# A change to a kernel

A Trainium2 kernel in raw Bass. Each change is traced through the code before it is run; then its result is given, and at the end why.

## The inputs

From the reference program:

~~~python
kernel_name = 'mk_seq_preln_d1_jaxref_r4_61c83c'
_drawn_inputs = setup_inputs
def setup_inputs(seed: int=0):
    np.random.seed(seed)
    _w = jnp.asarray
    def _L0_attn_setup():
        import jax, jax.numpy as jnp
        import numpy as np
        D_MODEL = 256
        N_HEADS = 16
        D_HEAD = D_MODEL // N_HEADS
        B, T = (2, 512)
        EPS = 1e-05
        key = jax.random.key(seed)
        ks = jax.random.split(key, 5)
        s = 1.0 / np.sqrt(D_MODEL)
        return {'x': jax.random.normal(ks[0], (B, T, D_MODEL), dtype=jnp.float32), 'W_q': jax.random.normal(ks[1], (D_MODEL, D_MODEL), dtype=jnp.float32) * s, 'W_k': jax.random.normal(ks[2], (D_MODEL, D_MODEL), dtype=jnp.float32) * s, 'W_v': jax.random.normal(ks[3], (D_MODEL, D_MODEL), dtype=jnp.float32) * s, 'W_o': jax.random.normal(ks[4], (D_MODEL, D_MODEL), dtype=jnp.float32) * s, 'gn_weight': jnp.ones((D_MODEL,), dtype=jnp.float32), 'gn_bias': jnp.zeros((D_MODEL,), dtype=jnp.float32)}
    _L0_attn_in = _L0_attn_setup()
    def _L0_ffn_setup():
        import jax, jax.numpy as jnp
        import numpy as np
        E = 8
        TOPK = 2
        PRIME = 11
        HASH_OFF = 7919
        N_SHARED = 1
        key = jax.random.key(seed)
        ks = jax.random.split(key, 8)
        B, T, C, Hs, Hr = (4, 2048, 256, 512, 256)
        sc = lambda k, shape, fan: jax.random.normal(k, shape, jnp.float32) * fan ** (-0.5)
        return {'x': jax.random.normal(ks[0], (B, T, C), jnp.float32), 't_emb': jax.random.normal(ks[1], (B, C), jnp.float32), 'sw1': sc(ks[2], (C, Hs), C), 'sb1': jnp.zeros((Hs,), jnp.float32), 'sw3': sc(ks[3], (C, Hs), C), 'sb3': jnp.zeros((Hs,), jnp.float32), 'sw2': sc(ks[4], (Hs, C), Hs), 'sb2': jnp.zeros((C,), jnp.float32), 'w1': sc(ks[5], (E, C, Hr), C), 'b1': jnp.zeros((E, Hr), jnp.float32), 'w2': sc(ks[6], (E, Hr, C), Hr), 'b2': jnp.zeros((E, C), jnp.float32)}
    _L0_ffn_in = _L0_ffn_setup()
    _d = {'L0_attn_x': _L0_attn_in['x'], 'L0_attn_W_q': _L0_attn_in['W_q'], 'L0_attn_W_k': _L0_attn_in['W_k'], 'L0_attn_W_v': _L0_attn_in['W_v'], 'L0_attn_W_o': _L0_attn_in['W_o'], 'L0_attn_gn_weight': _L0_attn_in['gn_weight'], 'L0_attn_gn_bias': _L0_attn_in['gn_bias'], 'L0_ffn_t_emb': _L0_ffn_in['t_emb'], 'L0_ffn_sw1': _L0_ffn_in['sw1'], 'L0_ffn_sb1': _L0_ffn_in['sb1'], 'L0_ffn_sw3': _L0_ffn_in['sw3'], 'L0_ffn_sb3': _L0_ffn_in['sb3'], 'L0_ffn_sw2': _L0_ffn_in['sw2'], 'L0_ffn_sb2': _L0_ffn_in['sb2'], 'L0_ffn_w1': _L0_ffn_in['w1'], 'L0_ffn_b1': _L0_ffn_in['b1'], 'L0_ffn_w2': _L0_ffn_in['w2'], 'L0_ffn_b2': _L0_ffn_in['b2']}
    _x0 = _d['L0_attn_x']
    _d['L0_attn_x'] = jax.random.normal(jax.random.fold_in(jax.random.key(seed), 1), (4, 1024, 256), dtype=_x0.dtype)
    del _x0
    return _d
def setup_inputs(seed=0):
    import zlib
    import numpy as np
    out = dict(_drawn_inputs(seed))
    spreads = {'L0_attn_gn_weight': (1.0, 0.2),
     'L0_attn_gn_bias': (0.0, 0.1),
     'L0_ffn_sb1': (0.0, 0.375),
     'L0_ffn_sb3': (0.0, 0.393),
     'L0_ffn_sb2': (0.0, 0.1),
     'L0_ffn_b1': (0.0, 0.503),
     'L0_ffn_b2': (0.0, 0.341)}
    factors = {}
    for name, (base, spread) in spreads.items():
        noise = np.random.default_rng([zlib.crc32(name.encode()), seed]).standard_normal(out[name].shape)
        drawn = base * np.exp(spread * noise) if base else spread * noise
        out[name] = jnp.asarray(drawn.astype(out[name].dtype))
    for name, factor in factors.items():
        out[name] = (out[name] * factor).astype(out[name].dtype)
    return out
~~~

## The kernel

This version passes the check below. Parts that the changes do not touch are left out, as marked.

~~~python
import itertools
from contextlib import ExitStack
import concourse.bass as bass
from concourse import mybir
F32 = mybir.dt.float32
F32R = mybir.dt.float32r
ALU = mybir.AluOpType
ACT = mybir.ActivationFunctionType
P = 128
NBATCH, T, D = 4, 1024, 256
CB = D // P
NH, DH = 16, 16
EPS = 1e-5
SUPER = 256
NSUP = T // SUPER
PARTS = NBATCH * NSUP
TILES = SUPER // P
CH = 64
CPS = SUPER // CH
CPB = T // CH
GROUPS = NH * DH // P
PAIRS = 4
NE = 8
HS, HR = 512, 256
MS, MR = HS // P, HR // P
HALF = T // 2
WARM_UP = (5, 2)
# ... lines 28 to 33 stand in the diff
MASK_W = 3 * P + CH + 4
class SplitWeight:
    def __init__(self, nc, ctx, name, shape, lo_first=False):
        if not lo_first:
            self.hi = ctx.enter_context(nc.sbuf_tensor(name + "_hi", shape, F32R))
        with nc.sbuf_tensor(name + "_raw", shape, F32) as self.raw:
            pass
        self.lo = ctx.enter_context(nc.sbuf_tensor(name + "_lo", shape, F32R))
        if lo_first:
            self.hi = ctx.enter_context(nc.sbuf_tensor(name + "_hi", shape, F32R))
    def flat(self, part, first=0, end=None):
        a = part[:, first:end]
        return a.rearrange("p a b -> p (a b)") if len(a.shape) == 3 else a.rearrange("p a b c -> p (a b c)")
class JoinedWeight:
    def __init__(self, nc, ctx, name, shape):
        p, n, *rest = shape
        with ExitStack() as at:
            at.enter_context(nc.sbuf_tensor(name + "_before", shape, F32))
            self.raw = at.enter_context(nc.sbuf_tensor(name + "_raw", shape, F32))
        self.both = ctx.enter_context(nc.sbuf_tensor(name + "_both", [p, 2 * n, *rest], F32R))
        self.hi, self.lo = self.both[:, 0:n], self.both[:, n:2 * n]
def moe_retention(nc, xa, xs, wattn, gnw, gnb, sw1, sw3, sw2, w1, w2, sb1, sb3, b1, sb2, b2, decay, masks, out):
    bias_dram = nc.dram_tensor("bias_scratch", [NE, D], F32).ap()
    x1_dram = nc.dram_tensor("x1_scratch", [NBATCH, P, NE * D], F32).ap()
    last = NBATCH - 1
    with ExitStack() as ctx:
        def sem(name):
            return ctx.enter_context(nc.semaphore(name))
        banks = [ctx.enter_context(nc.psum_tensor(f"bank{i}", [P, 512], F32)) for i in range(8)]
        p_bank, y_bank = banks[0:4], banks[4]
        a_bank, b_bank, c_bank = banks[5:8]
        last_out_bank = (c_bank, p_bank[2], y_bank, p_bank[3])
        h1_bank, h3_bank = (a_bank, p_bank[0]), (b_bank, p_bank[1])
        t2_bank = (b_bank, a_bank, p_bank[0], p_bank[1])
        e_bank, o_bank = (p_bank[2], p_bank[3], a_bank, b_bank), (y_bank, c_bank)
        def sb(name, shape, dt=F32, stack=ctx):
            return stack.enter_context(nc.sbuf_tensor(name, shape, dt))
        sw1_split = SplitWeight(nc, ctx, "sw1", [P, CB, HS])
        sw3_split = SplitWeight(nc, ctx, "sw3", [P, CB, HS])
        sw2_split = JoinedWeight(nc, ctx, "sw2", [P, MS, D])
# ... lines 74 to 89 left out
        s1b = sb("s1b", [P, MS])
        s3b = sb("s3b", [P, MS])
        r1b = sb("r1b", [P, NE, MR])
        slot_bias = sb("slot_bias", [P, NE, D])
# ... lines 94 to 97 left out
        with ExitStack() as phase1:
# ... lines 99 to 106 left out
            state = [sb_1(f"state{i}", [P, GROUPS, CPS + 1, 32]) for i in range(2)]
            qT = [sb_1(f"qT{i}", [P, GROUPS, SUPER]) for i in range(2)]
            keo = sb_1("keo", [P, CPS, GROUPS, 2, CH])
            kexp = sb_1("kexp", [P, CPS, GROUPS * PAIRS, 32])
            vexp = [sb_1(f"vexp{i}", [P, CPS, GROUPS * PAIRS, 32]) for i in range(2)]
            pm = [sb_1(f"pm{p}", [P, CPS * GROUPS, CH]) for p in range(PAIRS)]
            yhi, ylo = [None] * 2, [None] * 2
            for i in range(2):
                yhi[i] = sb_1(f"yhi{i}", [P, GROUPS, NE, P], F32R)
                if i:
                    with nc.sbuf_tensor("slot_scratch", [P, 3, D], F32) as slot_scratch:
# ... lines 118 to 130 left out
        ghi0 = sb("ghi0", [P, MS, HALF], F32R)
        glo0 = sb("glo0", [P, MS, HALF], F32R)
        xr = sb("xr", [P, NE, D])
        ghi = [ghi0, sb("ghi1", [P, MS, HALF], F32R)]
        glo = [glo0, sb("glo1", [P, MS, HALF], F32R)]
# ... lines 136 to 138 left out
        def const(name):
            return msk[:, slice(*MASK_COLS[name])]
        def slots_of_y():
            return y_bank[:].rearrange("p (g n s) -> p g s n", g=GROUPS, s=NE)
# ... lines 143 to 158 left out
        sc_done, pm_ready, y_done, yhi_ready, ylo_ready, y_stats = (
            sem(n) for n in ("sc_done", "pm_ready", "y_done", "yhi_ready", "ylo_ready", "y_stats"))
# ... lines 161 to 167 left out
        c2_landed, bias_landed, xr_landed, stored = (sem(n) for n in ("c2_landed", "bias_landed", "xr_landed", "stored"))
        xl_landed = [sem(f"xl{i}_landed") for i in range(2)]
        bias_part, bias_stored, slots_landed = sem("bias_part"), sem("bias_stored"), sem("slots_landed")
# ... lines 171 to 176 left out
        o_half = sem("o_half")
        e_done, gelu_ready, ehi_ready, elo_ready, slot_done, biased, o_ready = (
            sem(n) for n in ("e_done", "gelu_ready", "ehi_ready", "elo_ready", "slot_done", "biased", "o_ready"))
        block = ctx.enter_context(nc.Block())
        def ffn_piece(i):
            if i < 2:
                return (sw1_split, sw3_split)[i], slice(0, CB)
            if i == 6:
                return sw2_split, slice(0, MS)
            w, n = (w1_split, i - 2) if i < 6 else (w2_split, i - 7)
            return w, slice(2 * n, 2 * n + 2)
        @block.sync
        def _(sp):
            def load_x(h):
                if h >= NSUP:
                    sp.wait_ge(t_done, h - NSUP + 1)
                sp.dma_start(xin[h % NSUP][:], xa[h]).then_inc(x_landed[h % NSUP], 16)
            def load_ffn(i, half):
                w, at = ffn_piece(i)
                n = (at.stop - at.start) // 2
                at = slice(at.start + n * half, at.start + n * (half + 1))
                src = (sw1, sw3, w1, w1, w1, w1, sw2, w2, w2, w2, w2)[i]
                sp.dma_start(w.raw[:, at], src[:, at]).then_inc(ffn_landed[i], 16)
            def slots_of(x, j):
                return x.rearrange("p (s d) -> p s d", s=NE)[:, 2 * j:2 * j + 2, :]
            def store_x1(b, j):
                sp.wait_ge(x1_ready, b * 4 + (j + 1))
                sp.dma_start(slots_of(x1_dram[b], j), xres[:, 2 * j:2 * j + 2, :]).then_inc(x1_stored[j], 16)
            def next_xres(b, j):
                if b:
                    sp.wait_ge(x1_stored[j], b * 16)
                sp.dma_start(xres[:, 2 * j:2 * j + 2, :], slots_of(xs[b], j)).then_inc(xres_landed[j], 16)
# ... lines 209 to 219 stand in the diff
            load_x(0)
            sp.dma_start(msk[:], masks).then_inc(msk_landed, 16)
            load_x(1)
            sp.dma_start(dec[:], decay).then_inc(dec_landed, 16)
            load_x(2)
            load_x(3)
            sp.dma_start(gn_w[:], gnw).then_inc(gn_landed, 16)
            sp.dma_start(gn_b[:], gnb).then_inc(gn_landed, 16)
            load_x(4)
            load_ffn(0, 0)
            load_ffn(0, 1)
            load_x(5)
            load_ffn(1, 0)
            load_ffn(1, 1)
            sp.dma_start(bias_in[:, 0, :], b2).then_inc(bias_landed, 16)
            sp.dma_start(bias_in[1:NE, 1, :], b2[0:NE - 1]).then_inc(bias_landed, 16)
            sp.dma_start(bias_in[0:1, 1, :], b2[NE - 1:NE]).then_inc(bias_landed, 16)
            sp.dma_start(bias_in[:, 2, :], sb2.partition_broadcast(NE)).then_inc(bias_landed, 16)
            sp.dma_start(wo_raw[:], wattn[:, 3]).then_inc(w_landed[3], 16)
            for dst, src in ((s1b, sb1), (s3b, sb3), (r1b, b1)):
                sp.dma_start(dst[:], src).then_inc(c2_landed, 16)
            def step(h):
                b, s = h // NSUP, h % NSUP
                sp.wait_ge(sc_done, h + 1)
# ... lines 244 to 247 left out
                if h in LOAD_STEPS:
                    load_ffn(2 + LOAD_STEPS.index(h), 0)
                sp.wait_ge(s_done, h + 1)
# ... lines 251 to 254 left out
                if h in LOAD_STEPS:
                    load_ffn(2 + LOAD_STEPS.index(h), 1)
                sp.wait_ge(y_done, h + 1)
# ... lines 258 to 262 left out
                if h == 3:
                    sp.wait_ge(bias_part, 4)
                    sp.dma_start(bias_dram, bias_in[:, 0, :]).then_inc(bias_stored, 16)
                if h == 10:
                    sp.wait_ge(bias_stored, 16)
                if h in (10, 14):
                    load_slot_bias((h - 10) // 2)
                    load_slot_bias((h - 10) // 2 + 1)
                if h + 3 <= PARTS:
                    sp.wait_ge(t_done, h + 3)
                if h + 6 < PARTS:
                    load_x(h + 6)
                if h == 11:
                    load_xl(0, 0)
                if h == 13:
                    load_xl(0, 1)
            for h in range(PARTS):
                step(h)
            sp.dma_start(xr[:], x1_dram[0]).then_inc(xr_landed, 16)
            for j in (2, 3):
                store_x1(last - 1, j)
            for j in range(4):
                next_xres(last, j)
            sp.wait_ge(t2_done, 4)
            for half in range(2):
                load_xl(1, half)
            for j in range(4):
                store_x1(last, j)
# ... lines 291 to 304 stand in the diff
            def split_product(o, w, x, first=True, last=True):
                n = len(w)
                for c in range(n):
                    for j, (l, r) in enumerate(((0, 0), (1, 0), (0, 1))):
                        mm = nc.tensor.matmul(o, w[c][l], x[c][r], start=first and c == 0 and j == 0,
                                              stop=last and c == n - 1 and j == 2)
                return mm
            def wide_product(o, x, w):
                n = len(w)
                for c in range(n):
                    hi, lo = x[c]
                    nc.tensor.matmul(o.rearrange("p (k d) -> p k d", k=2), hi, w[c], start=c == 0, stop=c == n - 1, skip_group_check=True)
                    mm = nc.tensor.matmul(o[:, 0:D], lo, w[c][:, 0, :], start=False, stop=c == n - 1, skip_group_check=True)
                return mm
            def transpose_x(h):
                pe.wait_ge(xn_ready, h + 1)
                if h:
                    pe.wait_ge(qT_ready, h)
                for c in range(CB):
                    for t in range(TILES):
                        mm = nc.tensor.transpose(b_bank[:, c * SUPER + t * P:c * SUPER + (t + 1) * P],
                                                 xin[h % NSUP][:, t, c * P:(c + 1) * P], ident)
                mm.then_inc(t_done, 1)
            def project_v(h):
# ... lines 329 to 332 left out
                for t in range(TILES):
                    w = [(xhi[:, c, t * P:(t + 1) * P], xlo[:, c, t * P:(t + 1) * P]) for c in range(CB)]
                    mm = split_product(a_bank[:, t * D:(t + 1) * D], w, [(wqkv_split.hi[:, 2, c, :], wqkv_split.lo[:, 2, c, :]) for c in range(CB)])
                mm.then_inc(v_done, 1)
            def project_channels(bank, i, done):
                x = [(xhi[:, c, :], xlo[:, c, :]) for c in range(CB)]
                for g in range(GROUPS):
                    w = [(wqkv_split.hi[:, i, c, g * P:(g + 1) * P], wqkv_split.lo[:, i, c, g * P:(g + 1) * P]) for c in range(CB)]
                    mm = split_product(bank[:, g * SUPER:(g + 1) * SUPER], w, x)
                mm.then_inc(done, 1)
# ... lines 343 to 353 left out
            def k_by_tokens(h):
                pe.wait_ge(kT_ready, h + 1)
                for t in range(TILES):
                    for g in range(GROUPS):
                        o = (t * GROUPS + g) * P
                        mm = nc.tensor.transpose(c_bank[:, o:o + P], kT[:, g, t * P:(t + 1) * P], ident)
                mm.then_inc(kt_done, 1)
            def scores(h):
# ... lines 362 to 369 left out
                    pe.wait_ge(x1_ready, (b - 1) * 4 + 2)
                elif b > 1:
                    pe.wait_ge(x1_ready, (b - 1) * 4)
                for c in range(CPS):
                    for g in range(GROUPS):
                        o = (c * GROUPS + g) * CH
                        for p in range(PAIRS):
                            at = slice(32 * p, 32 * p + 32)
                            mm = nc.tensor.matmul(p_bank[p][:, o:o + CH], keo[at, c, g, :, :],
                                                  qT[h % 2][at, g, c * CH:(c + 1) * CH], start=True, stop=True)
                mm.then_inc(sc_done, 1)
            def state_sums(h):
                pe.wait_ge(kexp_copied, h + 1)
                pe.wait_ge(v_copied, h + 1)
                for c in range(CPS):
                    n = 2 - c % 2
                    for g in range(GROUPS):
                        o = (g * CPS + c) * 32
                        for p in range(PAIRS):
                            r = g * PAIRS + p
                            mm = nc.tensor.matmul(a_bank[32 * p:32 * p + 32, o:o + n * 32].rearrange("p (n e) -> p n e", n=n),
# ... lines 391 to 399 stand in the diff
                    for g in range(GROUPS):
# ... lines 401 to 417 stand in the diff
            def head_vars(b, bank):
                pe.wait_ge(gn_e, b + 1)
                nc.tensor.matmul(bank[:, 8:8 + GROUPS], headmean, y_e[:], start=True, stop=True).then_inc(gn_var, 1)
            def output_bias(b, bank):
                pe.wait_ge(bb_ready, b + 1)
                for c in range(CB):
                    mm = nc.tensor.matmul(bank[:, 0:D], y_bb[:, c, :], wo_raw[:, c, :], start=(c == 0), stop=(c == CB - 1))
                mm.then_inc(ob_done, 1)
            def output(b, j, bank):
                if j == 0:
                    pe.wait_ge(ylo_ready, (b + 1) * NSUP)
                    pe.wait_ge(wolo_ready, b + 1)
                for i in range(2):
                    w = [(yhi[b % 2][:, c, 2 * j + i, :], ylo[b % 2][:, c, 2 * j + i, :]) for c in range(CB)]
                    mm = split_product(bank[:, i * D:(i + 1) * D], w, [(wo_hi[:, c, :], wo_lo[:, c, :]) for c in range(CB)])
                mm.then_inc(o_done, 1)
            def step(h):
                b, s = h // NSUP, h % NSUP
                if h == 0:
                    project_k(1)
                state_sums(h)
                if 0 < h < PARTS - 1:
                    project_k(h + 1)
                if b and s == 0:
                    pe.wait_ge(pm_ready, h * PAIRS + 1)
                    head_means(b - 1, p_bank[0])
                if h + 1 < PARTS:
                    project_q(h + 1)
                else:
# ... lines 447 to 461 stand in the diff
                    pe.wait_ge(pm_ready, h * PAIRS + 2)
                    output_bias(b - 1, p_bank[1])
                if b and s >= 2 and h + 1 < PARTS:
                    for j in range(2 * (s - 2), 2 * (s - 2) + 2):
                        pe.wait_ge(pm_ready, h * PAIRS + (j + 1))
                        output(b - 1, j, p_bank[j])
                if h + 1 < PARTS:
                    k_by_tokens(h + 1)
                    project_v(h + 1)
                    if h + 2 < PARTS:
                        transpose_x(h + 2)
                    scores(h + 1)
            def transpose_x2(j):
                half, c = j // CB, j % CB
                if c == 0:
                    pe.wait_ge(xn2_ready, half + 1)
                for t in range(4):
                    mm = nc.tensor.transpose(t2_bank[j][:, t * P:(t + 1) * P],
                                             xl[:, 4 * half + t, c * P:(c + 1) * P], ident)
                mm.then_inc(t2_done, 1)
            def shared(b, i):
                half, m = i // MS, i % MS
                if i == 0:
                    pe.wait_ge(x2lo_ready, b * 4 + 2)
                elif i == MS:
# ... lines 487 to 493 left out
            def expert(b, q):
# ... lines 495 to 501 left out
                for m in range(MR):
                    w = [(w1_split.hi[:, e, c, m * P:(m + 1) * P], w1_split.lo[:, e, c, m * P:(m + 1) * P]) for c in range(CB)]
                    mm = split_product(e_bank[q % 4][:, m * 2 * P:(m + 1) * 2 * P], w, x)
                mm.then_inc(e_done, 1)
            def slot(b, s):
                if s in (0, 4):
                    pe.wait_ge(glo_ready, b * 8 + (s + 4))
                if s >= 2:
                    pe.wait_ge(o_ready, b * NE + (s - 1))
                half, at = s // 4, slice(s % 4 * P, (s % 4 + 1) * P)
                g = [(ghi[half][:, m, at], glo[half][:, m, at]) for m in range(MS)]
                w = [sw2_split.both[:, m::MS, :] for m in range(MS)]
# ... lines 514 to 522 left out
            def experts(b):
                for q in range(3):
                    expert(b, q)
                for q in range(3, NE):
                    expert(b, q)
                    slot(b, q - 3)
                for i in range(NE - 3, NE):
                    slot(b, i)
# ... lines 531 to 545 left out
            for h in range(PARTS):
# ... lines 547 to 550 left out
            head_means(last, c_bank)
            shared(0, 1)
            head_vars(last, c_bank)
            shared(0, 2)
            shared(0, 3)
            pe.wait_ge(x1_ready, last * 4)
            output_bias(last, p_bank[3])
            for j in range(4):
                if j == 3:
                    pe.wait_ge(ob_copied, NBATCH)
                output(last, j, last_out_bank[j])
            for i in range(MS, 2 * MS):
# ... lines 563 to 565 left out
            with pe.Fori(0, last) as b:
                experts(b)
                for i in range(2 * MS):
                    shared(b + 1, i)
            experts(last)
        @block.scalar
        def _(act):
# ... lines 573 to 595 left out
            def high_y(h):
                b, s = h // NSUP, h % NSUP
                act.wait_ge(y_done, h + 1)
# ... lines 599 to 614 left out
            def high_ffn(i):
                w, at = ffn_piece(i)
                act.wait_ge(ffn_landed[i], 32)
                if i >= 6:
                    nc.scalar.activation(w.raw[:, at], w.raw[:, at], ACT.Copy, scale=0.5 if i == 6 else 0.25).then_inc(ffn_scaled, 1)
                    act.wait_ge(ffn_scaled, i - 5)
                nc.scalar.activation(w.hi[:, at], w.raw[:, at], ACT.Copy).then_inc(ffn_hi, 1)
            def step(h):
# ... lines 623 to 625 left out
                if h + 1 < PARTS:
# ... lines 627 to 633 left out
                if h + 1 < PARTS:
                    copy_k(h + 1)
                    copy_v(h + 1)
                if h + 2 < PARTS:
                    high_x(h + 2)
                if h in HIGH_STEPS:
                    high_ffn(HIGH_STEPS.index(h))
# ... lines 641 to 652 left out
            def silu(b, i):
                m = i % MS
# ... lines 655 to 658 left out
            def high_gate(b, i):
                act.wait_ge(gf_ready, b * 8 + (i + 1))
                nc.scalar.activation(ghi[i // MS][:, i % MS, :], gf[i % 3][:], ACT.Copy).then_inc(ghi_ready, 1)
            def experts(b, more):
                for q in range(NE):
                    e = ORDER[q]
                    act.wait_ge(e_done, b * NE + (q + 1))
                    if q >= 2:
                        act.wait_ge(elo_ready, b * NE + (q - 1))
                    for m in range(MR):
                        ge = nc.scalar.activation(hf[q % 2][:, m, :], e_bank[q % 4][:, m * 2 * P:(m + 1) * 2 * P], ACT.Gelu,
                                                  bias=r1b[:, e, m:m + 1])
                    ge.then_inc(gelu_ready, 1)
                    act.wait_ge(gelu_ready, b * NE + (q + 1))
                    if q >= 4:
                        act.wait_ge(slot_done, b * NE + (q - 2))
                    nc.scalar.activation(ehi[expert_buffer(e)][:], hf[q % 2][:], ACT.Copy).then_inc(ehi_ready, 1)
                    if q == 1:
                        high_gate(b, 2 * MS - 1)
                if more:
                    for j in range(4):
                        high_x2(b + 1, j)
# ... lines 681 to 694 left out
            for h in range(PARTS):
# ... lines 696 to 700 left out
            high_wo(last)
            silu(0, 2)
            silu(0, 3)
            copy_bias(last, p_bank[3])
# ... lines 705 to 710 left out
            with act.Fori(0, last) as b:
                experts(b, True)
                for i in range(2 * MS):
# ... lines 714 to 716 left out
            experts(last, False)
        @block.vector
        def _(dve):
# ... lines 720 to 722 left out
            def ln_sums(h):
# ... lines 724 to 733 left out
                nc.vector.tensor_scalar(ln_ve[:], ln_mv[:, :, 1], EPS, None, ALU.add).then_inc(ln_var, 1)
# ... lines 735 to 748 left out
            def decay_q(h):
                dve.wait_ge(q_done, h + 1)
                nc.vector.tensor_tensor(qT[h % 2][:], b_bank[:].rearrange("p (g t) -> p g t", g=GROUPS), dec[:, 0],
                                        ALU.mult).then_inc(qT_ready, 1)
            def mask_scores(h, pairs):
                dve.wait_ge(sc_done, h + 1)
                for p in pairs:
                    nc.vector.tensor_tensor(pm[p][:], p_bank[p][:].rearrange("p (a i) -> p a i", i=CH),
                                            causal.unsqueeze(1).broadcast_to([P, CPS * GROUPS, CH]), ALU.mult).then_inc(pm_ready, 1)
            def add_state(h):
                b, s = h // NSUP, h % NSUP
                now = state[h % 2]
# ... lines 761 to 764 left out
                else:
                    dve.wait_ge(s_carried, b * (NSUP - 1) + s)
                    nc.vector.tensor_tensor(now[:, :, 1:3, :], sums[:, :, 0:2, :],
                                            now[:, :, 0, :].unsqueeze(2).broadcast_to([P, GROUPS, 2, 32]), ALU.add).then_inc(s_first, 1)
                dve.wait_ge(s_first, h + 1)
                nc.vector.tensor_tensor(now[:, :, 3:5, :], sums[:, :, 2:4, :],
                                        now[:, :, 2, :].unsqueeze(2).broadcast_to([P, GROUPS, 2, 32]), ALU.add).then_inc(s_ready, 1)
            def carry_state(h):
                if h % NSUP == NSUP - 1:
                    return
                now, then = state[h % 2], state[(h + 1) % 2]
# ... lines 776 to 779 left out
            def low_y(h):
                b, s = h // NSUP, h % NSUP
                at = slice(s * (SUPER // NE), (s + 1) * (SUPER // NE))
# ... lines 783 to 785 left out
                nc.vector.tensor_tensor(ylo[b % 2][:, :, :, at], slots_of_y(), yhi[b % 2][:, :, :, at].bitcast(F32),
                                        ALU.subtract).then_inc(ylo_ready, 1)
            def y_sums(h):
                dve.wait_ge(yhi_ready, h + 1)
                for g in range(GROUPS):
                    st = nc.vector.bn_stats(y_st[:, g, h % NSUP, :], y_bank[:, g * SUPER:(g + 1) * SUPER])
                st.then_inc(y_stats, 1)
            def gn_channels(b):
                passed(y_stats, (b + 1) * NSUP)
# ... lines 795 to 797 left out
            def gn_spread(b, bank):
# ... lines 799 to 804 left out
                nc.vector.tensor_tensor(y_e[:], y_dd[:], y_mv[:, :, 1], ALU.add).then_inc(gn_e, 1)
            def gn_eps(b, bank):
                dve.wait_ge(gn_var, b + 1)
                nc.vector.tensor_scalar(y_ve[:], bank[:, 8:8 + GROUPS], EPS, None, ALU.add).then_inc(gn_ve, 1)
# ... lines 809 to 815 left out
            def low_wo(b):
# ... lines 817 to 819 left out
                for c in range(CB):
                    lo = nc.vector.scalar_tensor_tensor(wo_lo[:, c, :], wo_raw[:, c, :], y_a[:, c:c + 1], wo_hi[:, c, :].bitcast(F32),
                                                        ALU.mult, ALU.subtract)
                lo.then_inc(wolo_ready, 1)
            def residual(b, j, bank):
# ... lines 825 to 827 left out
                nc.vector.tensor_tensor(part, bank[:], part, ALU.add).then_inc(x1_ready, 1)
            def step(h):
                b, s = h // NSUP, h % NSUP
                if h + 1 < PARTS:
# ... lines 832 to 838 left out
                else:
# ... lines 840 to 842 left out
                    low_x2(0, 0)
                    low_x2(0, 1)
                    low_x2(0, 2)
                    low_x2(0, 3)
                if b and s == 1:
                    low_wo(b - 1)
                if h + 3 < PARTS:
                    ln_sums(h + 3)
                elif h + 3 == PARTS:
                    ln2_sums(0, 0)
                elif h + 2 == PARTS:
                    ln2_sums(0, 1)
                if b and s == 0:
                    gn_eps(b - 1, p_bank[0])
                if h + 1 == PARTS:
# ... lines 858 to 865 left out
                if h + 3 < PARTS:
                    ln_apply(h + 3)
                else:
                    ln2_apply(0, h + 3 - PARTS)
# ... lines 870 to 872 left out
                if h + 2 < PARTS:
# ... lines 874 to 878 left out
            def ln2_sums(b, half):
                dve.wait_ge(xl_landed[half], (b + 1) * 16)
                for t in range(4):
                    bs = nc.vector.bn_stats(ln2_st[:, t, :], xl[:, 4 * half + t, :])
                bs.then_inc(ln2_stats, 1)
                passed(ln2_stats, b * 2 + (half + 1))
                for t in range(4):
                    ag = nc.vector.bn_aggr(ln2_mv[:, t, :], ln2_st[:, t, :])
                ag.then_inc(ln2_aggr, 1)
                dve.wait_ge(ln2_aggr, b * 2 + (half + 1))
                nc.vector.tensor_scalar(ln2_ve[:], ln2_mv[:, :, 1], EPS, None, ALU.add).then_inc(ln2_var, 1)
            def ln2_apply(b, half):
                dve.wait_ge(ln2_rstd, b * 2 + (half + 1))
                for t in range(4):
                    ts = nc.vector.tensor_scalar(xl[:, 4 * half + t, :], xl[:, 4 * half + t, :], ln2_mv[:, t, 0:1], ln2_r[:, t:t + 1],
                                                 ALU.subtract, ALU.mult)
                ts.then_inc(xn2_ready, 1)
            def turn_x2(b, first, end):
                for n in range(first, end):
# ... lines 898 to 905 left out
            def low_x2(b, j):
                half, c = j // CB, j % CB
                dve.wait_ge(x2hi_ready, b * 4 + (j + 1))
                at = slice(half * HALF, (half + 1) * HALF)
                src = t2_bank[j][:] if isinstance(b, int) and b == 0 else x2t[:, c, at]
                tt = nc.vector.tensor_tensor(x2lo[:, c, at], src, x2hi[:, c, at].bitcast(F32), ALU.subtract)
                if half == 0:
                    tt = nc.vector.tensor_tensor(x2lo[:, c, T:T + P], src[:, 0:P], x2hi[:, c, T:T + P].bitcast(F32), ALU.subtract)
                tt.then_inc(x2lo_ready, 1)
            def gate(b, i):
                m = i % MS
                if i >= 3:
                    dve.wait_ge(glo_ready, b * 8 + (i - 2))
                dve.wait_ge(h3_done, b * 8 + (i + 1))
                dve.wait_ge(sil_ready, b * 8 + (i + 1))
                nc.vector.scalar_tensor_tensor(gf[i % 3][:], h3_bank[i % 2][:], s3b[:, m:m + 1], sil[i % 2][:],
                                               ALU.add, ALU.mult).then_inc(gf_ready, 1)
            def low_gate(b, i):
                half, m = i // MS, i % MS
                dve.wait_ge(ghi_ready, b * 8 + (i + 1))
                nc.vector.tensor_tensor(glo[half][:, m, :], gf[i % 3][:], ghi[half][:, m, :].bitcast(F32),
                                        ALU.subtract).then_inc(glo_ready, 1)
            def low_expert(b, q):
                k = expert_buffer(ORDER[q])
                dve.wait_ge(ehi_ready, b * NE + (q + 1))
# ... lines 931 to 965 stand in the diff
            ln_apply(0)
            def low_w(i):
                lo, raw, hi = (w[:, (1, 0, 2)[i]] for w in (wqkv_split.lo, wqkv_split.raw, wqkv_split.hi))
                dve.wait_ge(whi_ready, i + 1)
                nc.vector.tensor_tensor(lo, raw, hi.bitcast(F32), ALU.subtract).then_inc(wlo_ready, 1)
            low_w(0)
            low_w(1)
            low_x(0)
            low_w(2)
            ln_sums(1)
            ln_apply(1)
            dve.wait_ge(msk_landed, 16)
            dve.wait_ge(dec_landed, 16)
            decay_k(0)
            decay_q(0)
            ln_sums(2)
            low_x(1)
            ln_apply(2)
            dve.wait_ge(gn_landed, 32)
            for h in range(PARTS):
                step(h)
            gate(0, 0)
            gn_spread(last, c_bank)
            low_gate(0, 0)
            gate(0, 1)
            gn_eps(last, c_bank)
            low_gate(0, 1)
            gn_affine(last)
            low_wo(last)
# ... lines 995 to 1013 stand in the diff
            def passed(s, value):
                pool.wait_ge(s, value)
                pool.sem_inc(pool_passed, 1)
            def ln_power(h):
                pool.wait_ge(ln_var, h + 1)
                nc.gpsimd.tensor_tensor(ln_r[:], ln_ve[:], minus_half[:, 0:TILES], ALU.pow).then_inc(ln_rstd, 1)
            def gn_power(b):
                pool.wait_ge(gn_ve, b + 1)
                nc.gpsimd.tensor_tensor(y_r[:], y_ve[:], minus_half[:, 0:GROUPS], ALU.pow).then_inc(gn_rstd, 1)
            def spread_bias(b):
                pool.wait_ge(gn_ready, b + 1)
                if b:
                    pool.wait_ge(ob_done, b)
                nc.gpsimd.tensor_copy(y_bb[:], y_b[:].unsqueeze(2).broadcast_to([P, GROUPS, P])).then_inc(bb_ready, 1)
            def bias_xres(b):
                pool.wait_ge(ob_copied, b + 1)
                for j in range(4):
                    pool.wait_ge(xres_landed[j], (b + 1) * 16)
                    part = xres[:, 2 * j:2 * j + 2, :]
                    nc.gpsimd.tensor_tensor(part, part, o_bias[:].unsqueeze(1).broadcast_to([P, 2, D]), ALU.add).then_inc(xres_biased, 1)
            def low_ffn(i):
                w, at = ffn_piece(i)
                passed(ffn_hi, i + 1)
                nc.gpsimd.tensor_tensor(w.lo[:, at], w.raw[:, at], w.hi[:, at].bitcast(F32), ALU.subtract).then_inc(ffn_lo, 1)
            def step(h):
                b, s = h // NSUP, h % NSUP
                if b and s == 0:
                    gn_power(b - 1)
                if b and s == 1:
                    spread_bias(b - 1)
                if h + 3 < PARTS:
                    ln_power(h + 3)
                if h + 3 >= PARTS and h + 1 < PARTS:
                    ln2_power(0, h + 3 - PARTS)
                if b and s == 0:
                    pool.wait_ge(gn_ready, b)
                elif h + 3 < PARTS:
                    pool.wait_ge(xn_ready, h + 4)
                elif h + 1 < PARTS:
                    pool.wait_ge(xn2_ready, h + 4 - PARTS)
                if h == 1:
                    slot_biases()
                if b and s == 1:
                    bias_xres(b - 1)
                if h in LOW_STEPS:
                    low_ffn(LOW_STEPS.index(h))
# ... lines 1060 to 1071 stand in the diff
                nc.gpsimd.tensor_tensor(at, at, bias_in[:, 1, :], ALU.add).then_inc(bias_part, 1)
                pool.wait_ge(bias_part, 1)
                nc.gpsimd.tensor_scalar(at, at, 0.5, None, ALU.mult).then_inc(bias_part, 1)
                pool.wait_ge(bias_part, 2)
                nc.gpsimd.tensor_tensor(at, at, bias_in[:, 2, :], ALU.add).then_inc(bias_part, 1)
                pool.wait_ge(bias_part, 3)
                nc.gpsimd.tensor_scalar(at, at, 0.5, None, ALU.mult).then_inc(bias_part, 1)
            nc.gpsimd.memset(minus_half[:], -0.5).then_inc(half_set, 1)
            pool.wait_ge(half_set, 1)
            nc.gpsimd.memset(kexp[:], 0.0).then_inc(kexp_cleared, 1)
            for h in range(3):
                ln_power(h)
            for h in range(PARTS):
                step(h)
# ... lines 1086 to 1095 stand in the diff
    time = (np.arange(CH // NE)[:, None] * NE + residue[None, :]).reshape(-1)
    t = (np.arange(CPS)[:, None] * CH + time[None, :]).reshape(-1).astype(np.float64)
    gamma = 1.0 - 2.0 ** (-5.0 - np.arange(NH, dtype=np.float64))
    head = (np.arange(GROUPS)[None, :] * P + np.arange(P)[:, None]) // DH
    decay = np.stack([gamma[head][:, :, None] ** t * DH ** -0.5, gamma[head][:, :, None] ** -t], 1).astype(np.float32)
    masks = np.zeros((P, MASK_W), np.float32)
    own = (np.arange(P)[:, None] // DH == np.arange(P)[None, :] // DH).astype(np.float32)
    masks[:, slice(*MASK_COLS["ident"])] = np.eye(P)
    masks[:, slice(*MASK_COLS["blockmask"])] = own
    masks[:, slice(*MASK_COLS["headmean"])] = own / DH
    masks[:, slice(*MASK_COLS["causal"])] = np.tile(time[None, :] >= time[:, None], (2, 1))
    masks[:, slice(*MASK_COLS["fade"])] = gamma[head] ** SUPER
    masks[:, slice(*MASK_COLS["parity"])] = (np.arange(P)[:, None] // DH % 2) == np.arange(2)[None, :]
    return decay, masks, residue
def kernel(**inputs):
    import numpy as np
    import concourse.bacc as bacc
    from concourse.bass_utils import run_bass_kernel_spmd
    f = {k: np.asarray(v) for k, v in inputs.items()}
    decay, masks, residue = constants()
    def by_partition(w):
        return w.reshape(-1, P, w.shape[-1]).transpose(1, 0, 2)
    x = f["L0_attn_x"].reshape(NBATCH, CPB, CH // NE, NE, D)[:, :, :, residue, :]
    x_chunks = x.reshape(NBATCH * NSUP, TILES, P, D).transpose(0, 2, 1, 3)
    x_slots = x.transpose(0, 3, 1, 2, 4).reshape(NBATCH, NE, P, D).transpose(0, 2, 1, 3).reshape(NBATCH, P, NE * D)
    arrays = {
# ... lines 1122 to 1131 left out
        "sb1": f["L0_ffn_sb1"].reshape(MS, P).T,
        "sb3": f["L0_ffn_sb3"].reshape(MS, P).T,
# ... lines 1134 to 1145 left out
    y = got.reshape(NBATCH, CPB, CH // NE, NE, D)
    return y[:, :, :, np.argsort(residue), :].reshape(NBATCH, T, D)
~~~

## The check

Each version is built for the chip and then run in the instruction-level simulator with its race detector on. The run must end, and the outputs must be finite and agree with the reference within bounds. A version can fail by a data race, a semaphore race, a deadlock, NaN or inf, wrong values, a read of memory that it has not written, or a refusal by the build. The simulator fills memory that was never written with NaN and refuses most reads of bytes that still belong to an earlier tile. The race detector takes semaphore waits and drains, with what follows from them, as order. Queue order serves between TensorE's matmuls and transposes, except in the row-tile case below; on another engine it does not order a compute instruction's write after an earlier compute instruction's read, whatever the distance. It also counts as data races, when nothing orders them, two engines on one PSUM bank and 32-partition quadrant, reads included; two matmuls from different row tiles of one tiling mode into one bank and quadrant; and two Pool instructions in which different Q7 cores both read or both write the same 16 partitions, the cores being counted from each operand's start partition. A wait on an engine's compute instruction covers its earlier compute instructions. Most reads of SBUF or PSUM bytes last written under another tensor's name are refused, padding included.

## Change 1, to the kernel above

~~~diff
--- before.py
+++ after.py
@@ -28,6 +28,7 @@
 ORDER = [NE - 1] + list(range(NE - 1))
 HIGH_STEPS = (0, 1, 2, 3, 4, 6, 7, 8, 10, 11, 12)
 LOAD_STEPS = (0, 1, 2, 3, 4, 5, 6, 7, 9)
+LN2_GATES, BIAS_GATES = (1, 2, 3, 4), (5, 6)
 LOW_STEPS = (2, 3, 4, 6, 7, 8, 10, 11, 12, 14, 15)
 MASK_COLS = dict(ident=(0, P), blockmask=(P, 2 * P), headmean=(2 * P, 3 * P), causal=(3 * P, 3 * P + CH),
                   parity=(3 * P + CH, 3 * P + CH + 2), fade=(3 * P + CH + 2, 3 * P + CH + 4))
@@ -209,11 +210,10 @@
             def load_slot_bias(j):
                 at = slice(2 * j, 2 * j + 2)
                 sp.dma_start(slot_bias[:, at, :], bias_dram[at].partition_broadcast(P)).then_inc(slots_landed, 16)
-            def store(b, ends):
-                for first, end in zip((0,) + ends, ends):
-                    sp.wait_ge(o_ready, b * NE + end)
-                    at = slice(first, end)
-                    sp.dma_start(out[b].rearrange("p (s d) -> p s d", s=NE)[:, at, :], xr[:, at, :]).then_inc(stored, 16)
+            def store(b, first, end):
+                sp.wait_ge(o_ready, b * NE + end)
+                at = slice(first, end)
+                sp.dma_start(out[b].rearrange("p (s d) -> p s d", s=NE)[:, at, :], xr[:, at, :]).then_inc(stored, 16)
             def load_xl(b, half):
                 at = slice(4 * half, 4 * half + 4)
                 sp.dma_start(xl[:, at, :], x1_dram[b].rearrange("p (s d) -> p s d", s=NE)[:, at, :]).then_inc(xl_landed[half], 16)
@@ -291,14 +291,17 @@
             for j in range(4):
                 sp.wait_ge(x1_stored[j], NBATCH * 16)
             for b in range(last):
-                store(b, (4, 8))
-                sp.wait_ge(stored, (b + 1) * 32)
-                sp.dma_start(xr[:], x1_dram[b + 1]).then_inc(xr_landed, 16)
+                store(b, 0, 4)
                 if b + 2 < NBATCH:
                     sp.wait_ge(x2t_ready, (b + 1) * 2)
                     for half in range(2):
                         load_xl(b + 2, half)
-            store(last, (4, 7, 8))
+                store(b, 4, 8)
+                sp.wait_ge(stored, (b + 1) * 32)
+                sp.dma_start(xr[:], x1_dram[b + 1]).then_inc(xr_landed, 16)
+            store(last, 0, 4)
+            store(last, 4, 7)
+            store(last, 7, 8)
             sp.wait_ge(stored, last * 32 + 48)
         @block.tensor
         def _(pe):
@@ -391,9 +394,9 @@
                                                   kexp[:, c, r, :], vexp[h % 2][:, c, r, :].unsqueeze(1).broadcast_to([P, n, 32]),
                                                   start=(c == 0 and g == 0), stop=True, skip_group_check=True)
                 mm.then_inc(s_done, 1)
-            def from_state(h):
+            def from_state(h, opens):
                 pe.wait_ge(s_ready, h + 1)
-                if h:
+                if h and opens:
                     pe.wait_ge(y_stats, h)
                 first = 0 if h % NSUP else 1
                 for c in range(first, CPS):
@@ -401,17 +404,23 @@
                         o = g * SUPER + c * CH
                         for p in range(PAIRS):
                             at = slice(32 * p, 32 * p + 32)
-                            nc.tensor.matmul(y_bank[at, o:o + CH], state[h % 2][at, g, c, :], qT[h % 2][at, g, c * CH:(c + 1) * CH],
-                                             start=(c == first and g == 0), stop=False, skip_group_check=True)
-            def from_scores(h):
+                            mm = nc.tensor.matmul(y_bank[at, o:o + CH], state[h % 2][at, g, c, :], qT[h % 2][at, g, c * CH:(c + 1) * CH],
+                                                  start=(opens and c == first and g == 0), stop=not opens, skip_group_check=True)
+                if not opens:
+                    mm.then_inc(y_done, 1)
+            def from_scores(h, opens):
                 pe.wait_ge(pm_ready, (h + 1) * PAIRS)
+                if h and opens:
+                    pe.wait_ge(y_stats, h)
                 for c in range(CPS):
                     for g in range(GROUPS):
                         o = g * SUPER + c * CH
                         for p in range(PAIRS):
                             mm = nc.tensor.matmul(y_bank[32 * p:32 * p + 32, o:o + CH], vexp[h % 2][:, c, g * PAIRS + p, :],
-                                                  pm[p][:, c * GROUPS + g, :], start=False, stop=True, skip_group_check=True)
-                mm.then_inc(y_done, 1)
+                                                  pm[p][:, c * GROUPS + g, :], start=(opens and c == 0 and g == 0), stop=not opens,
+                                                  skip_group_check=True)
+                if not opens:
+                    mm.then_inc(y_done, 1)
             def head_means(b, bank):
                 pe.wait_ge(gn_aggr, b + 1)
                 nc.tensor.matmul(bank[:, 0:GROUPS], headmean, y_mv[:, :, 0], start=True, stop=True).then_inc(gn_mean, 1)
@@ -447,15 +456,18 @@
                     transpose_x2(0)
                     pe.wait_ge(pm_ready, h * PAIRS + 1)
                     output(b - 1, 2, p_bank[2])
-                from_state(h)
-                if h + 1 == PARTS:
+                if h + 1 < PARTS:
+                    from_scores(h, True)
+                    from_state(h, False)
+                else:
+                    from_state(h, True)
                     transpose_x2(1)
                     pe.wait_ge(pm_ready, h * PAIRS + 2)
                     output(b - 1, 3, p_bank[3])
                     for j in (2, 3):
                         pe.wait_ge(pm_ready, h * PAIRS + (j + 1))
                         transpose_x2(j)
-                from_scores(h)
+                    from_scores(h, False)
                 if b and s == 0:
                     head_vars(b - 1, p_bank[0])
                 if b and s == 1:
@@ -931,35 +943,52 @@
                 nc.vector.tensor_tensor(elo[k][:], hf[q % 2][:], ehi[k][:].bitcast(F32), ALU.subtract).then_inc(elo_ready, 1)
             def add_slot(b, s):
                 if s == 0:
-                    dve.wait_ge(biased, b + 1)
+                    dve.wait_ge(biased, (b + 1) * 2)
                 dve.wait_ge(slot_done, b * NE + (s + 1))
                 nc.vector.tensor_tensor(xr[:, s, :], o_bank[s % 2][:, 0:D], xr[:, s, :], ALU.add).then_inc(o_half, 1)
                 dve.wait_ge(o_half, b * NE + (s + 1))
                 nc.vector.tensor_tensor(xr[:, s, :], o_bank[s % 2][:, D:2 * D], xr[:, s, :], ALU.add).then_inc(o_ready, 1)
             def experts(b, more):
-                runs = itertools.pairwise((0, 4, 6, 11, 16, 21, 26, 32))
+                runs = itertools.pairwise(itertools.accumulate((0, 2, 1, 2, 5, 5, 5, 5, 4, 3)))
                 def turn():
                     if more:
                         turn_x2(b + 1, *next(runs))
                 turn()
                 low_expert(b, 0)
+                turn()
                 low_expert(b, 1)
                 low_gate(b, 2 * MS - 1)
                 turn()
-                for q in range(2, NE - 1):
+                low_expert(b, 2)
+                add_slot(b, 0)
+                for q in range(3, NE - 1):
                     low_expert(b, q)
+                    turn()
                     add_slot(b, q - 2)
-                    turn()
                 low_expert(b, NE - 1)
+                add_slot(b, NE - 4)
+                turn()
                 add_slot(b, NE - 3)
-                for half in range(2):
-                    if more:
-                        low_x2(b + 1, 2 * half)
-                        low_x2(b + 1, 2 * half + 1)
-                    add_slot(b, NE - 2 + half)
-            def next_ln(b, i):
-                if b < last and i >= MS:
-                    (ln2_sums, ln2_apply)[i % 2](b + 1, (i - MS) // 2)
+                if more:
+                    low_x2(b + 1, 0)
+                    low_x2(b + 1, 1)
+                turn()
+                add_slot(b, NE - 2)
+                if more:
+                    low_x2(b + 1, 2)
+                    low_x2(b + 1, 3)
+                add_slot(b, NE - 1)
+            def beside_gates(b, i):
+                if 0 < b < last and i in LN2_GATES:
+                    n = LN2_GATES.index(i)
+                    (ln2_sums, ln2_apply)[n % 2](b + 1, n // 2)
+                if i in BIAS_GATES:
+                    n = BIAS_GATES.index(i)
+                    if n == 0:
+                        dve.wait_ge(xr_landed, (b + 1) * 16)
+                        dve.wait_ge(slots_landed, 64)
+                    at = slice(4 * n, 4 * n + 4)
+                    nc.vector.tensor_tensor(xr[:, at, :], xr[:, at, :], slot_bias[:, at, :], ALU.add).then_inc(biased, 1)
             for i in range(2):
                 nc.vector.memset(vexp[i][:], 0.0).then_inc(v_cleared, 1)
             ln_sums(0)
@@ -995,19 +1024,25 @@
             gate(0, 2)
             gate(0, 3)
             low_gate(0, 2)
+            ln2_sums(1, 0)
             for j in range(4):
                 residual(last, j, last_out_bank[j])
+            ln2_apply(1, 0)
             for i in range(4, 8):
                 gate(0, i)
                 low_gate(0, i - 1)
-                next_ln(0, i)
+                if i == 4:
+                    ln2_sums(1, 1)
+                if i == 5:
+                    ln2_apply(1, 1)
+                beside_gates(0, i)
             for b in range(last):
                 experts(b, True)
                 for i in range(2 * MS):
                     gate(b + 1, i)
                     if i:
                         low_gate(b + 1, i - 1)
-                    next_ln(b + 1, i)
+                    beside_gates(b + 1, i)
             experts(last, False)
         @block.gpsimd
         def _(pool):
@@ -1060,12 +1095,6 @@
             def ln2_power(b, half):
                 pool.wait_ge(ln2_var, b * 2 + (half + 1))
                 nc.gpsimd.tensor_tensor(ln2_r[:], ln2_ve[:], minus_half[:], ALU.pow).then_inc(ln2_rstd, 1)
-            def experts(b, more):
-                pool.wait_ge(xr_landed, (b + 1) * 16)
-                nc.gpsimd.tensor_tensor(xr[:], xr[:], slot_bias[:], ALU.add).then_inc(biased, 1)
-                if more:
-                    ln2_power(b + 1, 0)
-                    ln2_power(b + 1, 1)
             def slot_biases():
                 pool.wait_ge(bias_landed, 64)
                 at = bias_in[:, 0, :]
@@ -1086,10 +1115,9 @@
             gn_power(last)
             spread_bias(last)
             bias_xres(last)
-            pool.wait_ge(slots_landed, 64)
             with pool.Fori(0, last) as b:
-                experts(b, True)
-            experts(last, False)
+                ln2_power(b + 1, 0)
+                ln2_power(b + 1, 1)
 def constants():
     import numpy as np
     residue = np.array([3 * s % NE for s in range(NE)])
~~~

### Trace

1. The diff, hunk by hunk.
 - Constants `LN2_GATES` (1..4) and `BIAS_GATES` (5, 6) are new.
 - SP `store(b, first, end)` is now one DMA. In the SP tail, `load_xl(b + 2)` sits between the two stores and the `xr` load comes last. It touches `stored`, `xr`, `xl`.
 - PE `from_state` and `from_scores` get `opens`. For h < 15 the scores open `y_bank` and the state product closes it with `y_done`.
 - DVE `experts` has new `runs`, `turn()` places, `add_slot` places and `low_x2` places. It touches `xr`, `o_bank` (`y_bank`, `c_bank`), `o_half`, `o_ready`, `x2t`.
 - `next_ln` becomes `beside_gates`, which also adds `slot_bias` to `xr` on DVE. `biased` counts 2 per batch.
 - The DVE tail places `ln2_sums(1, ..)` and `ln2_apply(1, ..)` by hand.
 - Pool loses its bias add and `slots_landed` wait, and keeps six `ln2_power` calls in the loop.

2. SP stores. `stored` gains 16 twice per batch, so `(b + 1) * 32` is the exact total. The last batch gives 3*32 + 48 = 144 with three stores. `load_xl(b + 2)` waits `x2t_ready` at `(b+1)*2`, whose turns happen in DVE `experts(b)`. Those turns do not need the later `xr` load, so moving the load makes no cycle.

3. PE `y_bank`, h = 1. `from_scores(1, True)` waits `pm_ready` 8 and `y_stats` 1, then starts at c = 0, g = 0 for each p. Does each quadrant get its clear before other columns? The p loop is innermost, so quadrants 0..3 are cleared by the first four matmuls. By the Trainium skill's PSUM page, later columns with clear bits are overwritten, and `from_state` then adds where bits are set. At h = 4, `first` is 1, so chunk 0 has the scores alone, which is right. Those columns never see `stop=True`, and that page says `last_mm` has no effect. Row tile p of `from_state` writes only quadrant p.

4. `y_done` for h < 15 rides on the last matmul of `from_state`, after the scores, and PE matmuls complete in program order. At h = 15, `from_state(h, True)` opens and `from_scores(h, False)` closes, with one `y_done`. `pm` is rewritten by `mask_scores(h + 1)` after `sc_done` h + 2, behind both products on PE. This closes.

5. Bias on DVE. `beside_gates(0, 5)` waits `xr_landed` 16 and `slots_landed` 64 (four loads of 16, steps 10 and 14). It adds slots 0..3, and i = 6 adds 4..7. `add_slot(b, 0)` waits `(b + 1) * 2`: 2, 4, 6, 8. The trips over b + 1 = 1, 2, 3 wait `xr_landed` 32, 48, 64, and the three later loads supply them. This closes with the store, `stored`, load, landed chain.

6. LN2 on DVE. Batch 1 is done by hand, batches 2 and 3 at gates 1..4. Could `bn_aggr` of half 1 overwrite `ln2_mv` while `ln2_apply` of half 0 reads it? `passed(ln2_stats, ..)` stands between; the body of DVE's `passed` is left out, but its Pool namesake waits on that semaphore, and the new `bn_stats` follow the apply on the same engine. Pool needs `bias_xres(last)` before `ln2_power(1, 0)`. That needs nothing of `ln2_apply(1, 0)`, and `ln2_sums(1, 0)` does not wait for Pool. No cycle.

7. `turn()` counts. The accumulated bounds are 0, 2, 3, 5, 10, 15, 20, 25, 29, 32, which is nine runs. The calls are 1 at the start, 1 after expert 0, 1 after the gate, 4 in the loop over q = 3..6, 1 after `low_expert(b, NE - 1)` and 1 after the first `low_x2` pair: nine. `low_x2(b + 1, 0)` comes before pieces 29..31. Whether ACT's `high_x2` waits for half 0 only is in lines left out.

8. `add_slot` calls, by hand with NE = 8. After `low_expert(b, 2)`: slot 0. The loop `for q in range(3, NE - 1)` has q = 3, 4, 5, 6, and `add_slot(b, q - 2)` gives slots 1, 2, 3, 4. Then `low_expert(b, NE - 1)` and `add_slot(b, NE - 4)`: slot 4 again. Then slots 5, 6, 7. That is nine calls; slot 4 is added twice.

9. Is the second call for slot 4 harmless by some wait? At b = 0 it waits `slot_done` 5, already met. It reads `o_bank[0][:, 0:D]`, that is `y_bank`. Then `dve.wait_ge(o_half, b * NE + (s + 1))` asks for 5, which the first call has already supplied. So its second add reads `xr[:, 4, :]` with no wait on the add just issued that writes it. The Trainium skill's VectorE page says the drain does not make a same-engine read after write safe.

10. The PSUM side. PE `slot(b, 6)` uses `o_bank[0]` as well and waits `o_ready` at `b * NE + (s - 1)` = 5. The first `add_slot(b, 4)` supplies the fifth increment. The duplicate call reads `y_bank` afterwards on DVE and nothing printed makes `slot(0, 6)` wait for it. Lines 514 to 522 are left out; even a wait there on `elo_ready` 8 would be met by `low_expert(0, 7)`, which is issued before the duplicate. So the PE write and the DVE reads of one bank and the same quadrants are unordered.

11. Consequences further on. `o_ready` reaches 6 through the duplicate, so `slot(0, 7)` may overwrite `c_bank` before slot 5 is read, and SP may store slots too early. `o_ready` and `o_half` gain 9 per batch against a stride of 8. Slot 4 also gets its product twice, giving wrong values even on a lucky schedule.

12. Weighing. The `y_bank` reorder, the moved bias and the moved LN2 close on printed waits. The duplicate `add_slot(b, 4)` does not: on every schedule of batch 0 it leaves the `xr` read after write and the `y_bank` read against PE's slot 6 unordered. The detector meets that before outputs are compared, so the forecast is a data race, with wrong values behind it.

Verdict before the run: it fails with a data race (chance of passing: 3 in 100).

### Result

The version failed with a data race.

~~~text
RaceCondition: Single-core race (core 0)
READ(xr) without proper synchronization with prior op WRITE(xr) which is DVE instruction #515, but this READ is only synchronized with DVE instructions through #514.
Prior Instruction I-5769 : DVE TensorTensor wait:S[o_half]>=5 out=[dt.float32@xr_set+1024:[[2048, 128], [1, 256]]] in=[dt.float32@bank4_set+256:[[512, 128], [1, 256]], dt.float32@xr_set+1024:[[2048, 128], [1, 256]]] op=AluOpType.add  update:S[o_ready]++1
Current Instruction I-5773 : DVE TensorTensor wait:S[slot_done]>=5 out=[dt.float32@xr_set+1024:[[2048, 128], [1, 256]]] in=[dt.float32@bank4_set:[[512, 128], [1, 256]], dt.float32@xr_set+1024:[[2048, 128], [1, 256]]] op=AluOpType.add  update:S[o_half]++1
~~~

## Trying a fix

Steps 8 and 9 found it. `xr_set+1024` is slot 4; I-5769 is the second add of its first `add_slot`, I-5773 the first add of the repeat. The `slot_done` wait at 5 does not cover DVE #515. One call must go; `add_slot(b, NE - 4)` is the surplus one.

~~~diff
--- before.py
+++ after.py
@@ -967,5 +967,4 @@
                     add_slot(b, q - 2)
                 low_expert(b, NE - 1)
-                add_slot(b, NE - 4)
                 turn()
                 add_slot(b, NE - 3)
~~~

Slots 0 to 7 are then added once each, so `o_half` and `o_ready` gain 8 per batch and match every stride of `NE`. Slot 4 keeps its place before `low_expert(b, NE - 1)`, as in the passing kernel, so no new wait cycle comes in. The remaining risk is `low_x2(b + 1, 0)` ahead of the last turned pieces: ACT's wait there is left out, but `x2t_ready` counting two per batch makes a wait per half likely. Chance of passing: 90 in 100.

The patched version passed the check.

The run confirms that one `add_slot` call per slot passes the check; the patched version was not run on a chip. The patch cures the fault and adds no wait. It keeps the first of slot 4's two calls, before `low_expert(b, NE - 1)`, and drops the one after it. The forecast guessed at ACT's left-out wait in `high_x2`. No run tested the other hunks alone, so none is proven by itself.

## Why change 1 failed

The rule comes from the message and from the VectorE page of the Trainium skill: a same-engine read after write needs a wait or its equivalent, and a wait that earlier increments have already met gives no order after a write issued since.

A chip would be harmed: by the code, the repeat adds `o_bank[0]` to slot 4 again, whether the bank still holds slot 4's product or already what `slot(b, 6)` writes. The subtraction of `low_expert(b, NE - 1)` stands between the two reported adds, and that page measured that one intervening DVE op removes the stale read, so the harm does not rest on that pair alone.

Before the change, `range(2, NE - 1)` gave slots 0 to 4 and the next call was `NE - 3`, so no slot repeated.

The trace in hindsight. The forecast was right, and step 8 decided it by listing nine `add_slot` calls.

Step 9 describes a neighbouring pair, the repeated call's second add after its first. The message names the pair before it: the repeated call's first add after the first call's second add. Both come from the same repeat.

The `y_bank` conflict of step 10 and the early `o_ready` of step 11 were never reported, since the run stopped at the `xr` read; the patched version has neither, as the repeat is gone.

Step 6 rested on DVE's left-out `passed`, so step 12 said too much when it had the moved LN2 close on printed waits. Step 7 left ACT's `high_x2` open. The patched version keeps the LN2 placement, the nine turns and the `low_x2` order, and the check found no fault in them.

To carry over. When a software-pipelined loop is re-cut and calls are written out after it, list every index that the loop and the tail pass to each call. A repeated index can meet waits that are already satisfied, and it shifts every later count of the semaphores that the call increments.
